# Attention stage: QKV projection, its PSUM evacuation and the row statistics rescheduled within each iteration

A Trainium2 kernel in raw Bass, reviewed for correctness before it was run.

## The reference

~~~python
import numpy as np
import jax
import jax.numpy as jnp
def _softmax(x, axis=-1):
    return jax.nn.softmax(x, axis=axis)
def _gelu(x):
    return jax.nn.gelu(x, approximate=True)
def _silu(x):
    return jax.nn.silu(x)
def _sigmoid(x):
    return jax.nn.sigmoid(x)
def _layernorm(x, axis=-1, eps=1e-05):
    m = jnp.mean(x, axis=axis, keepdims=True)
    v = jnp.var(x, axis=axis, keepdims=True)
    return (x - m) / jnp.sqrt(v + eps)
def _scatter_add(tgt, idx, src, axis=0):
    return tgt.at[idx].add(src)
def _segment_sum(src, seg, n):
    return jax.ops.segment_sum(src, seg, n)
kernel_name = 'mk_audio_tower_d1_tok_audfeat768_r4_e4d5e6'
def setup_inputs(seed: int=0):
    np.random.seed(seed)
    _w = jnp.asarray
    def _rec_inputs():
        import jax
        import jax.numpy as jnp
        _rk = jax.random.key(seed)
        x = -4.65018e-05 + 0.999886 * jax.random.normal(jax.random.fold_in(_rk, 1), (128, 256, 192), jnp.float32)
        return x
    x = _rec_inputs()
    def _L0_tok_setup():
        import jax, jax.numpy as jnp
        import numpy as np
        key = jax.random.key(seed)
        ks = jax.random.split(key, 8)
        B, S, TD, DM = (16, 1024, 192, 192)
        s = 0.02
        return {'text_embeddings': jax.random.normal(ks[0], (B, S, TD), jnp.float32), 'W_w': jax.random.normal(ks[1], (DM, TD), jnp.float32) * s, 'W_b': jax.random.normal(ks[2], (DM,), jnp.float32) * s, 'b': jnp.zeros((DM,), jnp.float32), 'V_w': jax.random.normal(ks[3], (1, DM), jnp.float32) * s, 'V_b': jax.random.normal(ks[4], (1,), jnp.float32) * s, 'P_w': jax.random.normal(ks[5], (DM, TD), jnp.float32) * s, 'P_b': jax.random.normal(ks[6], (DM,), jnp.float32) * s, 'patch_len': 4, 'stride': 2}
    _L0_tok_all = _L0_tok_setup()
    _L0_tok_in = {k: v for k, v in _L0_tok_all.items() if k in ('W_w', 'W_b', 'b', 'V_w', 'V_b', 'P_w', 'P_b')}
    del _L0_tok_all
    def _L0_attn_setup():
        import jax, jax.numpy as jnp
        import numpy as np
        NUM_HEADS = 8
        def _attn(q, k, v, scale):
            a = jax.nn.softmax(jnp.einsum('bhqd,bhkd->bhqk', q, k) * scale, axis=-1)
            return jnp.einsum('bhqk,bhkd->bhqd', a, v)
        key = jax.random.key(seed)
        k1, k2, k3 = jax.random.split(key, 3)
        B, N, C = (8, 256, 192)
        x = jax.random.normal(k1, (B, N, C), dtype=jnp.float32)
        w_qkv = jax.random.normal(k2, (3 * C, C), dtype=jnp.float32) * 0.02
        w_proj = jax.random.normal(k3, (C, C), dtype=jnp.float32) * 0.02
        b_proj = jnp.zeros((C,), dtype=jnp.float32)
        return {'x': x, 'w_qkv': w_qkv, 'w_proj': w_proj, 'b_proj': b_proj}
    _L0_attn_all = _L0_attn_setup()
    _L0_attn_in = {k: v for k, v in _L0_attn_all.items() if k in ('w_qkv', 'w_proj', 'b_proj')}
    del _L0_attn_all
    def _L0_ffn_setup():
        import jax, jax.numpy as jnp
        import numpy as np
        DIM = 192
        HIDDEN = 192
        NUM_EXPERTS = 4
        B, S = (16, 512)
        key = jax.random.key(seed)
        ks = jax.random.split(key, 7)
        sd = 1.0 / np.sqrt(DIM)
        sh = 1.0 / np.sqrt(HIDDEN)
        return {'x': jax.random.normal(ks[0], (B, S, DIM), dtype=jnp.float32), 'router_w': jax.random.uniform(ks[1], (DIM, NUM_EXPERTS), jnp.float32, -sd, sd), 'router_b': jax.random.uniform(ks[2], (NUM_EXPERTS,), jnp.float32, -sd, sd), 'w1': jax.random.uniform(ks[3], (NUM_EXPERTS, DIM, HIDDEN), jnp.float32, -sd, sd), 'b1': jax.random.uniform(ks[4], (NUM_EXPERTS, HIDDEN), jnp.float32, -sd, sd), 'w2': jax.random.uniform(ks[5], (NUM_EXPERTS, HIDDEN, DIM), jnp.float32, -sd, sd), 'b2': jax.random.uniform(ks[6], (NUM_EXPERTS, DIM), jnp.float32, -sd, sd)}
    _L0_ffn_all = _L0_ffn_setup()
    _L0_ffn_in = {k: v for k, v in _L0_ffn_all.items() if k in ('router_w', 'router_b', 'w1', 'b1', 'w2', 'b2')}
    del _L0_ffn_all
    return {'x': x, 'L0_tok_W_w': _L0_tok_in['W_w'], 'L0_tok_W_b': _L0_tok_in['W_b'], 'L0_tok_b': _L0_tok_in['b'], 'L0_tok_V_w': _L0_tok_in['V_w'], 'L0_tok_V_b': _L0_tok_in['V_b'], 'L0_tok_P_w': _L0_tok_in['P_w'], 'L0_tok_P_b': _L0_tok_in['P_b'], 'L0_attn_w_qkv': _L0_attn_in['w_qkv'], 'L0_attn_w_proj': _L0_attn_in['w_proj'], 'L0_attn_b_proj': _L0_attn_in['b_proj'], 'L0_ffn_router_w': _L0_ffn_in['router_w'], 'L0_ffn_router_b': _L0_ffn_in['router_b'], 'L0_ffn_w1': _L0_ffn_in['w1'], 'L0_ffn_b1': _L0_ffn_in['b1'], 'L0_ffn_w2': _L0_ffn_in['w2'], 'L0_ffn_b2': _L0_ffn_in['b2']}
def reference(x, L0_tok_W_w, L0_tok_W_b, L0_tok_b, L0_tok_V_w, L0_tok_V_b, L0_tok_P_w, L0_tok_P_b, L0_attn_w_qkv, L0_attn_w_proj, L0_attn_b_proj, L0_ffn_router_w, L0_ffn_router_b, L0_ffn_w1, L0_ffn_b1, L0_ffn_w2, L0_ffn_b2):
    import jax
    import jax.numpy as jnp
    def _L0_tok_ref(text_embeddings, W_w, W_b, b, V_w, V_b, P_w, P_b, patch_len, stride):
        import jax, jax.numpy as jnp
        import numpy as np
        B, S, TD = text_embeddings.shape
        A = jnp.tanh(jnp.einsum('bst,dt->bsd', text_embeddings, W_w) + W_b + b)
        scores = jnp.einsum('bsd,od->bso', A, V_w)[..., 0] + V_b[0]
        starts = jnp.arange(0, S - patch_len + 1, stride)
        idx = starts[:, None] + jnp.arange(patch_len)
        sw = scores[:, idx]
        w = jax.nn.softmax(sw, axis=-1)
        xw = text_embeddings[:, idx]
        attended = jnp.einsum('bpl,bplt->bpt', w, xw)
        return jnp.einsum('bpt,dt->bpd', attended, P_w) + P_b
    def _L0_attn_ref(x, w_qkv, w_proj, b_proj):
        import jax, jax.numpy as jnp
        import numpy as np
        NUM_HEADS = 8
        def _attn(q, k, v, scale):
            a = jax.nn.softmax(jnp.einsum('bhqd,bhkd->bhqk', q, k) * scale, axis=-1)
            return jnp.einsum('bhqk,bhkd->bhqd', a, v)
        B, N, C = x.shape
        H = NUM_HEADS
        hd = C // H
        g = hd // 3
        scale = hd ** (-0.5)
        qkv = (x @ w_qkv.T).reshape(B, N, 3, H, hd).transpose(2, 0, 3, 1, 4)
        q, k, v = (qkv[0], qkv[1], qkv[2])
        q3, q4, q5 = (q[..., :g], q[..., g:2 * g], q[..., 2 * g:])
        k3, k4, k5 = (k[..., :g], k[..., g:2 * g], k[..., 2 * g:])
        v3, v4, v5 = (v[..., :g], v[..., g:2 * g], v[..., 2 * g:])
        def merge(o):
            return o.transpose(0, 2, 1, 3).reshape(B, N, C // 3)
        x3 = merge(_attn(q4, jnp.concatenate([k3, k4], axis=2), jnp.concatenate([v3, v4], axis=2), scale))
        x4 = merge(_attn(q5, jnp.concatenate([k3, k5], axis=2), jnp.concatenate([v3, v5], axis=2), scale))
        x5 = merge(_attn(q5, jnp.concatenate([k4, k5], axis=2), jnp.concatenate([v4, v5], axis=2), scale))
        out = jnp.concatenate([x3, x4, x5], axis=2)
        return out @ w_proj.T + b_proj
    def _L0_ffn_ref(x, router_w, router_b, w1, b1, w2, b2):
        import jax, jax.numpy as jnp
        import numpy as np
        DIM = 192
        HIDDEN = 192
        NUM_EXPERTS = 4
        B, S = (16, 512)
        logits = jnp.einsum('bsd,de->bse', x, router_w) + router_b
        probs = jax.nn.softmax(logits, axis=-1)
        idx = jnp.argmax(probs, axis=-1)
        dispatch = jax.nn.one_hot(idx, NUM_EXPERTS, dtype=x.dtype)
        h = jnp.einsum('bsd,edh->besh', x, w1) + b1[None, :, None, :]
        h = jax.nn.gelu(h, approximate=False)
        y = jnp.einsum('besh,ehd->besd', h, w2) + b2[None, :, None, :]
        out = jnp.einsum('besd,bse->bsd', y, dispatch)
        out = out + x
        return out
    h = _L0_tok_ref(x, L0_tok_W_w, L0_tok_W_b, L0_tok_b, L0_tok_V_w, L0_tok_V_b, L0_tok_P_w, L0_tok_P_b, 4, 2)
    h = h + _L0_attn_ref(_layernorm(h, axis=-1), L0_attn_w_qkv, L0_attn_w_proj, L0_attn_b_proj)
    h = h + _L0_ffn_ref(_layernorm(h, axis=-1), L0_ffn_router_w, L0_ffn_router_b, L0_ffn_w1, L0_ffn_b1, L0_ffn_w2, L0_ffn_b2)
    return h
_drawn_inputs = setup_inputs
def setup_inputs(seed=0):
    import zlib
    import numpy as np
    out = dict(_drawn_inputs(seed))
    spreads = {'L0_tok_b': (0.0, 2.0), 'L0_attn_b_proj': (0.0, 0.1)}
    factors = {'L0_tok_W_b': 43.384, 'L0_ffn_b1': 4.532}
    for name, (base, spread) in spreads.items():
        noise = np.random.default_rng([zlib.crc32(name.encode()), seed]).standard_normal(out[name].shape)
        drawn = base * np.exp(spread * noise) if base else spread * noise
        out[name] = jnp.asarray(drawn.astype(out[name].dtype))
    for name, factor in factors.items():
        out[name] = (out[name] * factor).astype(out[name].dtype)
    return out
~~~

## The kernel before

This version passed the check below.

Parts that the change does not touch are left out, as marked.

~~~python
import numpy as np
import concourse.bass as bass
from concourse import mybir
from contextlib import ExitStack
F32 = mybir.dt.float32
F16 = mybir.dt.float16
BF16 = mybir.dt.bfloat16
ALU = mybir.AluOpType
ACT = mybir.ActivationFunctionType
AX = mybir.AxisListType
C = 192
CA, CB = 128, 64
NT = 128
NP = 127
NS = 112
S = 256
HEADS, GRP, QUAD = 8, 2, 4
G8 = C // HEADS // 3
SCALE = float(C // HEADS) ** -0.5
EPS = 1e-5
NE = 4
HID = 192
HCH = NE * HID // 128
FAR = 2.0 ** 15
G = 4
SPLITS = (("wqkv", 512), ("wproj", C), ("wrouter", NE), ("w1", NE * HID))
# ... lines 27 to 32 left out
def tokenize(nc, t, dram, NB):
    NG = NB // G
    with ExitStack() as ctx:
        sb = lambda name, shape, dt=F32: ctx.enter_context(nc.sbuf_tensor(name, shape, dt))
        ps = lambda name, shape, dt=F32: ctx.enter_context(nc.psum_tensor(name, shape, dt))
        sem = lambda name: ctx.enter_context(nc.semaphore(name))
# ... lines 39 to 88 left out
        def _(sp):
            xt_d = dram["xt"]
            def load_xt(g, par):
                if within(g, NG):
                    sp.wait_ge(pool_split, seen(g * 4 - 4))
                    for dst, lo, hi in ((xt_a[:, par], 0, CA), (xt_b[0:CB, par], CA, C), (xt_b[CB:128, par], CA, C)):
                        src = xt_d[bass.ds(g, 1), :, lo:hi, :].rearrange("g b c s -> c (g b) s")
                        sp.dma_start(dst, src).then_inc(xt_in[par], 16)
            for dst, src in ((wtf[0][:, :], dram["wt"][0:128, :]), (wtf[1][:, :], dram["wt"][128:256, :]),
# ... lines 98 to 154 left out
        def _(act):
# ... lines 156 to 165 left out
            def body(i, par, half):
                for k in range(G):
# ... lines 168 to 177 left out
                    if within(u, NB):
                        act.wait_ge(pe_h, seen(u + 1))
                        nc.scalar.activation(t.h[:, bass.ds(u * C, C)], ph[1 - two][:, 0:C], ACT.Copy).then_inc(act_h, 1)
                    if k == 1 and within(i - 1, NG):
                        act.wait_ge(dve_shifted, seen(i))
# ... lines 183 to 185 left out
        def _(dve):
# ... lines 187 to 261 left out
            def body(i, par, half):
                for k in range(G):
# ... lines 264 to 288 left out
                    if within(u, NB):
                        dve.wait_ge(act_h, seen(u + 1))
                        nc.vector.bn_stats(t.stats[:, bass.ds(u * 6, 6)], t.h[:, bass.ds(u * C, C)]).then_inc(dve_stats, 1)
                    if isinstance(i, int) and 2 <= n < 12:
                        later_weights(n - 2)
# ... lines 294 to 355 left out
def norm_terms(nc, t, NB, name):
    with ExitStack() as ctx:
        sb = lambda n, shape: ctx.enter_context(nc.sbuf_tensor(name + n, shape, F32))
        step, var_made, root_made = (ctx.enter_context(nc.semaphore(name + n)) for n in ("step", "var_made", "root_made"))
        mean, gap, sq, var, root, near = (sb(x, [128, NB]) for x in ("mean", "gap", "sq", "var", "root", "near"))
        st = t.stats[:, 0:6 * NB].rearrange("p (b s) -> p b s", s=6)
        block = ctx.enter_context(nc.Block())
        @block.vector
# ... lines 364 to 390 left out
def attend(nc, t, NB):
    with ExitStack() as ctx:
        sb = lambda name, shape, dt=F32: ctx.enter_context(nc.sbuf_tensor(name, shape, dt))
        ps = lambda name, shape, dt=F32: ctx.enter_context(nc.psum_tensor(name, shape, dt))
        sem = lambda name: ctx.enter_context(nc.semaphore(name))
        U = 4
        NQ, NK = 3 * HEADS, 3 * HEADS
# ... lines 398 to 436 left out
        pe_half = [sem(f"pe_half{u}") for u in range(4)]
        pe_s1 = [sem(f"pe_s1{u}") for u in range(4)]
        pe_s0 = [sem(f"pe_s0{u}") for u in range(4)]
        act_e5, act_e1, act_e0 = ([sem(f"act_e{n}{u}") for u in range(4)] for n in (5, 1, 0))
        pe_pv = sem("pe_pv")
        act_ot, pe_on, dve_inv, dve_att = sem("act_ot"), sem("pe_on"), sem("dve_inv"), sem("dve_att")
        pe_proj, dve_h = sem("pe_proj"), sem("dve_h")
        block = ctx.enter_context(nc.Block())
        def loop(eng, body):
            for i in range(-4, 3):
                body(i, i % U)
            rounds = (NB - 7) // U
            with eng.Fori(0, rounds) as j:
                for r in range(U):
                    body(j * U + (3 + r), (3 + r) % U)
            for i in range(3 + U * rounds, NB + 3):
                body(i, i % U)
        @block.sync
        def _(sp):
            def ready(signal, count):
                sp.wait_ge(signal, count)
                sp.sem_inc(sp_ready, 1)
            def body(i, r):
                if within(i + 3, NB):
                    ready(pool_x, seen(i + 4))
                    if within(i + 2, NB):
                        ready(pe_qkv, seen(i + 3))
                    sp.dma_start_transpose(xt[:, :, :], hx[:, (r + 1) % 2, :]).then_inc(dma_x, 16)
                if within(i + 2, NB):
                    if within(i, NB):
                        ready(pe_ma[1], seen(2 * (i + 1)))
                        ready(pe_mb[1], seen(i + 1))
                    if within(i - 2, NB):
                        ready(pe_s0[3], seen(i - 1))
                    ready(pool_k, seen(i + 3))
                    sp.dma_start_transpose(kt[:, (r + 2) % U].rearrange("p k g n -> p (k g) n"), qk[:, r % 2, K0:K0 + 768]).then_inc(dma_k, 16)
                    ready(pool_q, seen(i + 3))
                    sp.dma_start_transpose(qt[:, r % 2].rearrange("p k g n -> p (k g) n"), qk[:, r % 2, 0:512]).then_inc(dma_q, 16)
                if within(i - 2, NB):
                    ready(pool_y, seen(i - 1))
                    if within(i - 3, NB):
                        ready(pe_proj, seen(i - 2))
                    sp.dma_start_transpose(yt[:, :, :], ay[:, :]).then_inc(dma_y, 16)
                if within(i + 1, NB):
                    ready(dve_min, seen(i + 2))
                    ready(pool_q5, seen(i + 2))
                    if within(i - 1, NB):
                        ready(pe_s0[3], seen(i))
                    sp.dma_start_transpose(qm[:, (r + 1) % 2].rearrange("p v g n -> p (v g) n"), qk[:, (r + 1) % 2, 0:768]).then_inc(dma_qm, 16)
            loop(sp, body)
        def z_reader(i, use):
            while not isinstance(i, int) or i >= -4:
                i, use = (i, 0) if use else (i - 1, 1)
                if use == 0 and within(i + 3, NB):
                    return act_v, i + 4
                if use == 1 and within(i - 2, NB):
                    return dve_h, i - 1
            return consts, 0
        @block.tensor
        def _(pe):
            full = lambda j: slice(32 * j, 32 * j + 32)
            short = lambda j: slice(32 * j, 32 * j + 24)
            def products(i, r, u):
                g, lo = u // 2, 2 * (u % 2)
                ahead, gm = (1, 1) if u < 2 else (2, 0)
                bm, rk, rq = i + ahead, (r + ahead) % U, (r + ahead) % 2
                a, b, c, d = lo, lo + 1, 2 - lo, 3 - lo
                fourth, fifth = (c, d) if u < 2 else (d, c)
                has_s, has_m = within(i, NB), within(bm, NB)
                def score(o, j, kind, versions, half=g):
                    return nc.tensor.matmul(o, kt[full(j), r, kind, half, :], qm[full(j), r % 2, versions, half, :],
                                            start=True, stop=True, skip_group_check=True)
                def maximum(o, j, kind, cols, half=gm):
                    return nc.tensor.matmul(o, qt[short(j), rq, kind, half, :], kt[short(j), rk, cols, half, :],
                                            start=True, stop=True, skip_group_check=True)
                def large(do):
                    if do:
                        if u == 2:
                            pe.wait_ge(dma_k, seen(16 * (bm + 1)))
                            pe.wait_ge(dma_q, seen(16 * (bm + 1)))
                        pe.wait_ge(dve_ma[u - 1], seen(i + 2 if u < 3 else i + 3))
                        maximum(p_ma[:, 0:3, :], c, 1, slice(0, 3)).then_inc(pe_ma[u], 1)
                        maximum(p_ma[:, 4:7, :], d, 1, slice(0, 3)).then_inc(pe_ma[u], 1)
                def odd(do):
                    if do:
                        score(p_s[1][:, 2:4, :], b, 1, slice(0, 3, 2)).then_inc(pe_s1[u], 1)
                    if do:
                        pe.wait_ge(act_e5[u - 1] if u else act_e5[3], seen(i + 1 if u else i))
                        score(p_s5[:, 0:2, :], fifth, 2, slice(1, 3), 0)
                        score(p_s5[:, 2:4, :], fifth, 2, slice(1, 3), 1).then_inc(pe_half[u], 1)
                if has_s:
                    if u == 0:
                        pe.wait_ge(dma_qm, seen(16 * (i + 1)))
                    pe.wait_ge(act_e1[u - 1] if u else act_e1[3], seen(i + 1 if u else i))
                    score(p_s[1][:, 0:2, :], b, 0, slice(0, 2))
                if u == 2:
                    odd(has_s)
                    large(has_m)
                else:
                    large(has_m)
                    odd(has_s)
                if has_s:
                    pe.wait_ge(act_e0[u - 1] if u else act_e0[3], seen(i + 1 if u else i))
                    score(p_s[0][:, 0:2, :], a, 0, slice(0, 2))
                    score(p_s[0][:, 2:4, :], a, 1, slice(0, 3, 2)).then_inc(pe_s0[u], 1)
                if has_m:
                    pe.wait_ge(dve_mb[u - 1], seen(i + 2 if u < 3 else i + 3))
                    maximum(p_mb[:, 0:2, :], fourth, 0, slice(0, 2), 0)
                    maximum(p_mb[:, 2:4, :], fourth, 0, slice(0, 2), 1).then_inc(pe_mb[u], 1)
            def rows(o, x, name, bias=None):
                wa, wl, wb, wbl = t.split[name]
                nc.tensor.matmul(o, x[:, 0, :], wa[:, :], start=True, stop=False)
                nc.tensor.matmul(o, x[:, 0, :], wl[:, :], start=False, stop=False)
                nc.tensor.matmul(o, x[:, 1, :], wb[:, :], start=False, stop=False)
                nc.tensor.matmul(o, x[:, 1, :], wbl[:, :], start=False, stop=False)
                if bias is not None:
                    nc.tensor.matmul(o, ones16[:, :], bias[:, :], start=False, stop=False)
                return nc.tensor.matmul(o, x[:, 2, :], t.third[name][:, :], start=False, stop=True)
            def qkv_begin(i):
                wa, wl, wb, wbl = t.split["wqkv"]
                if within(i + 3, NB):
                    pe.wait_ge(dma_x, seen(16 * (i + 4)))
                    pe.wait_ge(*z_reader(i, 0))
                    nc.tensor.matmul(p_z[:, :], xt[:, 0, :], wa[:, :], start=True, stop=False)
                    nc.tensor.matmul(p_z[:, :], xt[:, 0, :], wl[:, :], start=False, stop=False)
                    nc.tensor.matmul(p_z[:, :], xt[:, 1, :], wb[:, :], start=False, stop=False)
            def qkv_end(i):
                if within(i + 3, NB):
                    nc.tensor.matmul(p_z[:, :], xt[:, 1, :], t.split["wqkv"][3][:, :], start=False, stop=False)
                    nc.tensor.matmul(p_z[:, :], xt[:, 2, :], t.third["wqkv"][:, :], start=False, stop=True).then_inc(pe_qkv, 1)
            def proj(i):
                if within(i - 2, NB):
                    pe.wait_ge(dma_y, seen(16 * (i - 1)))
                    pe.wait_ge(*z_reader(i, 1))
                    rows(p_z[:, 0:C], yt, "wproj", t.bproj).then_inc(pe_proj, 1)
            def outputs(b, r, g, kind):
                if within(b, NB):
                    if kind == 0:
                        pe.wait_ge(act_e0[2 * g + 1], seen(b + 1))
                        if g == 0:
                            pe.wait_ge(act_v, seen(b + 1))
                            pe.wait_ge(dve_att, seen(b))
                    if kind == 2 and g == 0:
                        pe.wait_ge(act_e5[3], seen(b + 1))
                    blocks = (slice(0, 2), slice(0, 3, 2), slice(1, 3))[kind]
                    for j in range(QUAD):
                        src = kind * 256 + 64 * j + 16 * g
                        last = nc.tensor.matmul(p_o[32 * j:32 * j + 32, blocks, :], vn[0:NP, r, src:src + 32],
                                                probs[0:NP, r % 2, QUAD * g + j, kind * 256:(kind + 1) * 256]
                                                .rearrange("p (x q) -> p x q", x=2),
                                                start=(kind == 0 and g == 0), stop=(kind == 2 and g == 1), skip_group_check=True)
                    if kind == 2 and g == 1:
                        last.then_inc(pe_pv, 1)
            def outputs_t(i):
                if within(i - 1, NB):
                    pe.wait_ge(act_ot, seen(i))
                    for x in range(3):
                        last = nc.tensor.transpose(p_o[:, x, :], ot[:, x, :], t.ident[:, :])
                    last.then_inc(pe_on, 1)
            def body(i, r):
                before = (r - 1) % U
                if isinstance(i, int) and i == -2:
                    pe.wait_ge(consts, 3)
                products(i, r, 0)
                outputs(i - 1, before, 0, 2)
                outputs(i - 1, before, 1, 0)
                products(i, r, 1)
                outputs(i - 1, before, 1, 1)
                outputs(i - 1, before, 1, 2)
                qkv_begin(i)
                products(i, r, 2)
                qkv_end(i)
                outputs_t(i)
                products(i, r, 3)
                proj(i)
                outputs(i, r, 0, 0)
                outputs(i, r, 0, 1)
            loop(pe, body)
        @block.scalar
        def _(act):
            def exponentials(i, r, u):
                if within(i, NB):
                    h = 2 * u
                    act.wait_ge(pe_s1[u], seen(i + 1))
                    nc.scalar.activation(probs[:, r % 2, h + 1, 0:512], p_s[1][:, :, :].rearrange("p x n -> p (x n)"), ACT.Exp,
                                         scale=SCALE).then_inc(act_e1[u], 1)
                    act.wait_ge(pe_half[u], seen(i + 1))
                    fifth = (3, 1, 2, 0)[u]
                    nc.scalar.activation(probs[:, r % 2, fifth:HEADS:QUAD, 512:768],
                                         p_s5[:, :, :].rearrange("p (h x) n -> p h (x n)", h=2), ACT.Exp, scale=SCALE).then_inc(act_e5[u], 1)
                    act.wait_ge(pe_s0[u], seen(i + 1))
                    nc.scalar.activation(probs[:, r % 2, h, 0:512], p_s[0][:, :, :].rearrange("p x n -> p (x n)"), ACT.Exp,
                                         scale=SCALE).then_inc(act_e0[u], 1)
            def body(i, r):
                exponentials(i, r, 0)
                exponentials(i, r, 1)
                if within(i - 1, NB):
                    act.wait_ge(pe_pv, seen(i))
                    nc.scalar.activation(ot[:, :, :], p_o[:, 0:3, :], ACT.Copy).then_inc(act_ot, 1)
                exponentials(i, r, 2)
                if within(i + 3, NB):
                    act.wait_ge(pe_qkv, seen(i + 4))
                    if isinstance(i, int) and i == -3:
                        act.wait_ge(consts, 3)
                    if within(i + 2, NB):
                        act.wait_ge(pool_q, seen(i + 3))
                    nc.scalar.activation(raw[:, :, :].rearrange("p s d -> p (s d)"), p_z[:, 0:320], ACT.Copy).then_inc(act_qk, 1)
                    nc.scalar.activation(vn[:, (r + 3) % U, :].rearrange("p (s d) -> p s d", d=32)[:, :, 0:G8],
                                         p_z[:, 320:512].rearrange("p (s d) -> p s d", d=G8), ACT.Copy).then_inc(act_v, 1)
                exponentials(i, r, 3)
            loop(act, body)
        @block.vector
        def _(dve):
            nc.vector.memset(qk[:, :, :].rearrange("p m n -> p (m n)"), 0.0)
            nc.vector.memset(vn[:, :, :].rearrange("p m n -> p (m n)"), 0.0).then_inc(zeros, 1)
            nc.vector.memset(ones16[:, :], 1.0).then_inc(consts, 1)
            dve.wait_ge(zeros, 1)
            for ring in range(2):
                last = nc.vector.memset(slots(ring, K0, NK)[:, :, 24:25], 1.0)
            last.then_inc(consts, 1)
            nc.vector.memset(vn[:, :, :].rearrange("p m (s d) -> p (m s) d", d=32)[:, :, G8:G8 + 1], 1.0).then_inc(consts, 1)
            def maxima(i, r, u):
                bm, pair = (i + 1, 2 + (1 - u)) if u < 2 else (i + 2, 1 - (u - 2))
                fourth = (2, 0, 3, 1)[u]
                q = (r + 1) % 2 if u < 2 else r % 2
                if within(bm, NB):
                    dve.wait_ge(pe_ma[u], seen(2 * (bm + 1)))
                    nc.vector.tensor_reduce(top[:, q, 6 * pair:6 * pair + 6].rearrange("p (e k) -> p e k", e=2),
                                            p_ma[:, :, :].rearrange("p (e k) n -> p e k n", e=2)[:, :, 0:3, 0:NP],
                                            AX.X, ALU.max, negate=True).then_inc(dve_ma[u], 1)
                    dve.wait_ge(pe_mb[u], seen(bm + 1))
                    nc.vector.tensor_reduce(top[:, q, 24 + 4 * fourth:28 + 4 * fourth], p_mb[:, :, 0:NP], AX.X, ALU.max, negate=True)\
                        .then_inc(dve_mb[u], 1)
            def body(i, r):
                maxima(i, r, 0)
                if within(i - 3, NB):
                    dve.wait_ge(dve_h, seen(i - 2))
                    nc.vector.bn_stats(t.stats[:, bass.ds((i - 3) * 6, 6)], t.h[:, bass.ds((i - 3) * C, C)])
                maxima(i, r, 1)
                if within(i + 1, NB):
                    dve.wait_ge(dve_mb[1], seen(i + 2))
                    got = top[:, (r + 1) % 2]
                    of5 = got[:, 0:24].rearrange("p (h k) -> p k h", k=3)
                    of4 = got[:, 24:40].rearrange("p (j g k) -> p k g j", g=2, k=2)
                    low = slots((r + 1) % 2, 0, NQ)[:, :, 24].rearrange("p (x h) -> p x h", x=3)
                    nc.vector.tensor_tensor(low[:, 0].rearrange("p (g j) -> p g j", g=2), of4[:, 0], of4[:, 1], ALU.min)
                    nc.vector.tensor_tensor(low[:, 1:3], of5[:, 0:2], of5[:, 2:3].broadcast_to([128, 2, HEADS]), ALU.min).then_inc(dve_min, 1)
                maxima(i, r, 2)
                if within(i - 1, NB):
                    dve.wait_ge(pe_on, seen(i))
                    on = p_o[:, 0:3, :].rearrange("p x (h d) -> p x h d", d=16)
                    nc.vector.reciprocal(inv[:, :, :], on[:, :, :, G8]).then_inc(dve_inv, 1)
                    dve.wait_ge(dve_inv, seen(i))
                    dve.wait_ge(pool_y, seen(i - 1))
                    nc.vector.tensor_tensor(att[:, :].rearrange("p (x h d) -> p x h d", x=3, d=G8), on[:, :, :, 0:G8],
                                            inv[:, :, :].unsqueeze(3).broadcast_to([128, 3, HEADS, G8]), ALU.mult).then_inc(dve_att, 1)
                maxima(i, r, 3)
                if within(i - 2, NB):
                    b = i - 2
                    dve.wait_ge(pe_proj, seen(b + 1))
                    nc.vector.tensor_tensor(t.h[:, bass.ds(b * C, C)], p_z[:, 0:C], t.h[:, bass.ds(b * C, C)], ALU.add).then_inc(dve_h, 1)
            loop(dve, body)
        @block.gpsimd
        def _(pool):
            nc.gpsimd.memset(one[:, :], 1.0)
            def halves(i, r):
                ring, both = (r + 1) % 2, 2 * HEADS
                q, k = slots(ring, 0, NQ), slots(ring, K0, NK)
                twice = lambda v, n: v.unsqueeze(2).broadcast_to([128, n, 2, G8])
                times = lambda n: one[:, :].unsqueeze(2).unsqueeze(3).broadcast_to([128, n, 2, G8])
                pool.wait_ge(act_qk, seen(i + 4))
                if isinstance(i, int) and i == -3:
                    pool.wait_ge(consts, 3)
                if within(i + 1, NB):
                    pool.wait_ge(dma_k, seen(16 * (i + 2)))
                nc.gpsimd.tensor_tensor(k[:, :, 0:16].rearrange("p s (z d) -> p s z d", z=2), twice(raw[:, both:, :], NK), times(NK), ALU.mult)\
                    .then_inc(pool_khigh, 1)
                pool.wait_ge(pool_khigh, seen(i + 4))
                nc.gpsimd.tensor_tensor(k[:, :, 16:24], raw[:, both:, :], k[:, :, 0:8], ALU.subtract).then_inc(pool_k, 1)
                if within(i + 1, NB):
                    pool.wait_ge(dma_qm, seen(16 * (i + 2)))
                nc.gpsimd.tensor_tensor(q[:, 0:both, :].rearrange("p s (z d) -> p s z d", z=2)[:, :, :, 0:G8],
                                        twice(raw[:, 0:both, :], both), times(both), ALU.mult).then_inc(pool_qhigh, 1)
                pool.wait_ge(pool_qhigh, seen(i + 4))
                nc.gpsimd.tensor_tensor(q[:, 0:both, 8:16], raw[:, 0:both, :], q[:, 0:both, 0:8], ALU.subtract).then_inc(pool_q, 1)
                pool.wait_ge(pool_q, seen(i + 4))
                nc.gpsimd.tensor_tensor(q[:, both:NQ, 0:24], q[:, HEADS:both, 0:24],
                                        one[:, :].unsqueeze(2).broadcast_to([128, HEADS, 24]), ALU.mult).then_inc(pool_q5, 1)
            def body(i, r):
                if within(i + 4, NB):
                    b = i + 4
                    nc.gpsimd.tensor_tensor(scaled[:, :], t.h[:, bass.ds(b * C, C)], t.rstd[:, bass.ds(b, 1)].broadcast_to([128, C]), ALU.mult)
                    nc.gpsimd.tensor_copy(moved[:, :], t.shift[:, bass.ds(b, 1)]).then_inc(pool_scaled, 1)
                    pool.wait_ge(pool_scaled, seen(b + 1))
                    nc.gpsimd.tensor_tensor(hn[:, :], scaled[:, :], moved[:, :].broadcast_to([128, C]), ALU.add)
                    if within(i + 2, NB):
                        pool.wait_ge(dma_x, seen(16 * (i + 3)))
                    nc.gpsimd.tensor_tensor(hx[:, r % 2, 0:C], scaled[:, :], moved[:, :].broadcast_to([128, C]), ALU.add).then_inc(pool_xhi, 1)
                    pool.wait_ge(pool_xhi, seen(b + 1))
                    nc.gpsimd.tensor_tensor(hx[:, r % 2, C:2 * C], hn[:, :], hx[:, r % 2, 0:C], ALU.subtract).then_inc(pool_x, 1)
                if within(i + 3, NB):
                    halves(i, r)
                if within(i - 1, NB):
                    pool.wait_ge(dve_att, seen(i))
                    if within(i - 2, NB):
                        pool.wait_ge(dma_y, seen(16 * (i - 1)))
                    nc.gpsimd.tensor_tensor(ay[:, 0:C], att[:, :], one[:, :].broadcast_to([128, C]), ALU.mult).then_inc(pool_yhi, 1)
                    pool.wait_ge(pool_yhi, seen(i))
                    nc.gpsimd.tensor_tensor(ay[:, C:2 * C], att[:, :], ay[:, 0:C], ALU.subtract).then_inc(pool_y, 1)
            loop(pool, body)
def feed_forward(nc, t, dram, NB):
    NG = NB // G
    NW = G * NT
    U = 4
    with ExitStack() as ctx:
        sb = lambda name, shape, dt=F32: ctx.enter_context(nc.sbuf_tensor(name, shape, dt))
        ps = lambda name, shape, dt=F32: ctx.enter_context(nc.psum_tensor(name, shape, dt))
        sem = lambda name: ctx.enter_context(nc.semaphore(name))
        hn = sb("f_hn", [128, 2, C])
        hx = sb("f_hx", [128, 2, G, 2 * C], F16)
        xt = sb("f_xt", [128, U, G, 3, 128], F16)
        res = sb("f_res", [128, U, G, C])
        pk = sb("f_pk", [128, U, G, 128], F16)
        pkt = sb("f_pkt", [128, 2, G, 128], F16)
        logit = sb("logit", [128, G, NE])
        top = sb("top", [128, G])
        ranked = sb("ranked", [128, G, NE])
        best = sb("best", [128, G])
        gel = sb("gel", [128, 2, NW])
        ghi = sb("gel_hi", [128, 3, NW], F16)
        glo = sb("gel_lo", [128, 3, NW], F16)
        out_sb = sb("out_sb", [128, 2, G, C])
        one = sb("f_one", [128, 1])
        p_log = ps("f_log", [128, G, NE])
        p_w = [ps(f"f_w{i}", [128, 512]) for i in range(3)]
        p_y = [ps(f"f_y{i}", [128, 512]) for i in range(G)]
        act_ln, pool_hi, pool_x, consts = sem("f_act_ln"), sem("f_pool_hi"), sem("f_pool_x"), sem("f_consts")
        dve_x = sem("f_dve_x")
        dma_x, dma_pk, sp_ready = sem("f_dma_x"), sem("f_dma_pk"), sem("f_sp_ready")
        pe_log = sem("f_pe_log")
        steps = [sem(f"f_pick{k}") for k in range(6)]
        dve_pick = sem("f_dve_pick")
        pe_w = [sem(f"f_pe_w{c}") for c in range(HCH)]
        act_g = [sem(f"f_act_g{c}") for c in range(HCH)]
        act_hi = [sem(f"f_act_hi{c}") for c in range(HCH)]
        dve_lo = [sem(f"f_dve_lo{c}") for c in range(HCH)]
        pe_w2 = [sem(f"f_pe_w2{c}") for c in range(HCH - 1)]
        pe_y, dve_y = sem("f_pe_y"), sem("f_dve_y")
        stored = [sem("stored_even"), sem("stored_odd")]
        block = ctx.enter_context(nc.Block())
        def loop(eng, body):
            for i in range(-2, 3):
                body(i, i % U, (i - 1) // 2)
            rounds = (NG - 5) // U
            with eng.Fori(0, rounds) as j:
                for r in range(U):
                    body(j * U + (3 + r), (3 + r) % U, j * 2 + (2 + r) // 2)
            for i in range(3 + U * rounds, NG + 1):
                body(i, i % U, (i - 1) // 2)
        @block.sync
        def _(sp):
            def ready(signal, count):
                sp.wait_ge(signal, count)
                sp.sem_inc(sp_ready, 1)
            def turn_x(i, r):
                if within(i + 2, NG):
                    ready(pool_x, seen((i + 3) * G))
                    if isinstance(i, int) and i < 0:
                        ready(dve_x, (i + 3) * 2 * G)
                    if isinstance(i, int) and i == -1:
                        ready(dma_x, 16)
                    if within(i - 2, NG):
                        ready(pe_w[HCH - 1], seen(i - 1))
                    sp.dma_start_transpose(xt[:, (r + 2) % U].rearrange("p g k n -> p (g k) n"),
                                           hx[:, r % 2].rearrange("p g n -> p (g n)")).then_inc(dma_x, 16)
            def body(i, r, half):
                if isinstance(i, int) and i < 0:
                    turn_x(i, r)
                if within(i - 1, NG):
                    ready(dve_y, seen(i * G))
                    for lo, hi in ((0, NS), (NS, NP)):
                        dst = dram["out"][bass.ds(i - 1, 1), :, lo:hi, :].rearrange("g b p d -> p (g b) d")
                        sp.dma_start(dst, out_sb[lo:hi, (r - 1) % 2, :, :]).then_inc(stored[(r - 1) % 2], 16)
                if within(i + 1, NG):
                    ready(dve_pick, seen(i + 2))
                    ready(pool_x, seen((i + 2) * G))
                    if within(i - 1, NG):
                        ready(pe_w[HCH - 1], seen(i))
                        ready(pe_w2[0], seen(i))
                    sp.dma_start_transpose(pkt[:, (r + 1) % 2], pk[:, (r + 1) % U].rearrange("p g n -> p (g n)")).then_inc(dma_pk, 16)
                if not isinstance(i, int) or i >= 0:
                    turn_x(i, r)
            loop(sp, body)
            for par in range(2):
                sp.wait_ge(stored[par], 32 * ((NG + 1 - par) // 2))
        @block.tensor
        def _(pe):
            (wa, wal, wb, wbl), wc = t.split["w1"], t.third["w1"]
            (ra, ral, rb, rbl), rc = t.split["wrouter"], t.third["wrouter"]
            def router(i, r):
                if within(i + 1, NG):
                    pe.wait_ge(dma_x, seen(16 * (i + 2)))
                    pe.wait_ge(steps[0], seen(i + 1))
                    for k in range(G):
                        x = xt[:, (r + 1) % U, k]
                        o = p_log[:, k, :]
                        nc.tensor.matmul(o, x[:, 0, :], ra[:, :], start=True, stop=False)
                        nc.tensor.matmul(o, x[:, 0, :], ral[:, :], start=False, stop=False)
                        nc.tensor.matmul(o, x[:, 1, :], rb[:, :], start=False, stop=False)
                        nc.tensor.matmul(o, x[:, 1, :], rbl[:, :], start=False, stop=False)
                        last = nc.tensor.matmul(o, x[:, 2, :], rc[:, :], start=False, stop=True)
                    last.then_inc(pe_log, 1)
            def up(i, r, c):
                if within(i, NG):
                    if c == 0:
                        pe.wait_ge(dma_x, seen(16 * (i + 1)))
                        pe.wait_ge(dma_pk, seen(16 * (i + 1)))
                    if c >= 3:
# ... lines 855 to 890 left out
        def _(act):
            def norm(i, k):
                n = (i + 2) * G + k
                if within(i + 2, NG):
                    act.wait_ge(pool_x, seen(n - 1))
                    if isinstance(n, int) and n < 2 * G + 2:
                        act.wait_ge(dve_x, seen(2 * n - 2))
                    nc.scalar.activation(hn[:, k % 2, :], t.h[:, bass.ds(n * C, C)], ACT.Identity,
                                         scale=t.rstd[:, bass.ds(n, 1)], bias=t.shift[:, bass.ds(n, 1)]).then_inc(act_ln, 1)
            def body(i, r, half):
                for c in range(HCH):
# ... lines 902 to 985 left out
        def _(pool):
            pool.wait_ge(consts, 1)
            def body(i, r, half):
# ... lines 989 to 993 left out
                for k in range(G):
# ... lines 995 to 1003 left out
                    if not first:
                        nc.gpsimd.tensor_tensor(x[:, 0:C], hn[:, k % 2, :], one[:, :].broadcast_to([128, C]), ALU.mult).then_inc(pool_hi, 1)
                    nc.gpsimd.tensor_tensor(res[:, ring, k, :], t.h[:, bass.ds(n * C, C)], hn[:, k % 2, :], ALU.add)
                    last = nc.gpsimd.tensor_tensor(pk[:, ring, k, 0:CB], hn[:, k % 2, CA:C], one[:, :].broadcast_to([128, CB]), ALU.mult)
                    if first:
# ... lines 1009 to 1013 left out
def audio_tower(nc, dram, NB):
    t = Tensors()
    with ExitStack() as ctx:
        sb = lambda name, shape, dt=F32: ctx.enter_context(nc.sbuf_tensor(name, shape, dt))
        t.h = sb("h", [128, NB * C])
        t.stats = sb("stats", [128, NB * 6])
        t.rstd = sb("rstd", [128, NB])
        t.shift = sb("shift", [128, NB])
# ... lines 1022 to 1031 left out
        with ExitStack() as first:
            own = lambda name, shape: first.enter_context(nc.sbuf_tensor(name, shape, F32))
            t.below, t.above = own("below", [128, 128]), own("above", [128, 128])
            half = lambda name, shape: first.enter_context(nc.sbuf_tensor(name, shape, F16))
# ... lines 1036 to 1042 left out
def kernel(x, L0_tok_W_w, L0_tok_W_b, L0_tok_b, L0_tok_V_w, L0_tok_V_b, L0_tok_P_w, L0_tok_P_b,
# ... lines 1044 to 1048 left out
    NB = x.shape[0]
# ... lines 1050 to 1076 left out
    dram = {n: nc.dram_tensor("in_" + n, a.shape, mybir.dt.from_np(a.dtype), kind="ExternalInput").ap() for n, a in arr.items()}
    dram["out"] = nc.dram_tensor("out", (NB // G, G, NP, C), F32, kind="ExternalOutput").ap()
# ... lines 1079 to 1082 left out
~~~

## The change

The attention stage runs a software pipeline in which every engine works on several blocks per iteration. The change finishes the QKV projection of block i+3 in one piece before the third group of score products. The scalar engine then evacuates it before the third group of exponentials, so the gpsimd engine can begin splitting q and k earlier. On the vector engine `bn_stats` moves behind the minimum that feeds the `qm` transpose, which takes it off the path to that transpose.

~~~diff
--- before.py
+++ after.py
@@ -603,10 +603,10 @@
                 products(i, r, 1)
                 outputs(i - 1, before, 1, 1)
                 outputs(i - 1, before, 1, 2)
                 qkv_begin(i)
+                qkv_end(i)
                 products(i, r, 2)
-                qkv_end(i)
                 outputs_t(i)
                 products(i, r, 3)
                 proj(i)
                 outputs(i, r, 0, 0)
@@ -632,9 +632,8 @@
                 exponentials(i, r, 1)
                 if within(i - 1, NB):
                     act.wait_ge(pe_pv, seen(i))
                     nc.scalar.activation(ot[:, :, :], p_o[:, 0:3, :], ACT.Copy).then_inc(act_ot, 1)
-                exponentials(i, r, 2)
                 if within(i + 3, NB):
                     act.wait_ge(pe_qkv, seen(i + 4))
                     if isinstance(i, int) and i == -3:
                         act.wait_ge(consts, 3)
@@ -642,8 +641,9 @@
                         act.wait_ge(pool_q, seen(i + 3))
                     nc.scalar.activation(raw[:, :, :].rearrange("p s d -> p (s d)"), p_z[:, 0:320], ACT.Copy).then_inc(act_qk, 1)
                     nc.scalar.activation(vn[:, (r + 3) % U, :].rearrange("p (s d) -> p s d", d=32)[:, :, 0:G8],
                                          p_z[:, 320:512].rearrange("p (s d) -> p s d", d=G8), ACT.Copy).then_inc(act_v, 1)
+                exponentials(i, r, 2)
                 exponentials(i, r, 3)
             loop(act, body)
         @block.vector
         def _(dve):
@@ -668,11 +668,8 @@
                     nc.vector.tensor_reduce(top[:, q, 24 + 4 * fourth:28 + 4 * fourth], p_mb[:, :, 0:NP], AX.X, ALU.max, negate=True)\
                         .then_inc(dve_mb[u], 1)
             def body(i, r):
                 maxima(i, r, 0)
-                if within(i - 3, NB):
-                    dve.wait_ge(dve_h, seen(i - 2))
-                    nc.vector.bn_stats(t.stats[:, bass.ds((i - 3) * 6, 6)], t.h[:, bass.ds((i - 3) * C, C)])
                 maxima(i, r, 1)
                 if within(i + 1, NB):
                     dve.wait_ge(dve_mb[1], seen(i + 2))
                     got = top[:, (r + 1) % 2]
@@ -680,8 +677,11 @@
                     of4 = got[:, 24:40].rearrange("p (j g k) -> p k g j", g=2, k=2)
                     low = slots((r + 1) % 2, 0, NQ)[:, :, 24].rearrange("p (x h) -> p x h", x=3)
                     nc.vector.tensor_tensor(low[:, 0].rearrange("p (g j) -> p g j", g=2), of4[:, 0], of4[:, 1], ALU.min)
                     nc.vector.tensor_tensor(low[:, 1:3], of5[:, 0:2], of5[:, 2:3].broadcast_to([128, 2, HEADS]), ALU.min).then_inc(dve_min, 1)
+                if within(i - 3, NB):
+                    dve.wait_ge(dve_h, seen(i - 2))
+                    nc.vector.bn_stats(t.stats[:, bass.ds((i - 3) * 6, 6)], t.h[:, bass.ds((i - 3) * C, C)])
                 maxima(i, r, 2)
                 if within(i - 1, NB):
                     dve.wait_ge(pe_on, seen(i))
                     on = p_o[:, 0:3, :].rearrange("p x (h d) -> p x h d", d=16)
~~~

## The check

The check is the build for the chip, then a run in the instruction-level simulator with its race detector on. The run must end, and the outputs must be finite and agree with the reference within bounds. The ways it can end:

A. it passes
B. a data race: two accesses to the same memory (SBUF, PSUM or DRAM) that nothing orders, a PSUM bank conflict among them
C. a semaphore race: a wait that different increments can meet, or an increment or clear that is not ordered with a wait and can change what the wait sees
D. deadlock or hang: instructions wait on each other for ever, whether the build finds the cycle, the simulator stops, or the run times out
E. NaN or inf turns up in an output or on the way
F. wrong values: finite, but they differ from the reference by more than the check allows
G. a read of memory that was never written or still holds another tile's data, or an access out of bounds
H. the build refuses the kernel: no space, an operand or instruction that the hardware rules do not allow, or a check of the builder such as low-precision accumulation
I. the chip stops the program with an error

## The review, before the run

**What moved.** `qkv_end(i)` fires `pe_qkv` = i+4 before `products(i, r, 2)` instead of after it. The ACT evacuation (`act_qk`, `act_v`) comes before `exponentials(i, r, 2)`. DVE's `bn_stats` follows `dve_min`.

**Deadlock.** ACT iteration i now waits for `pe_qkv` i+4 and `pool_q` i+3 before the third exponentials. The first needs `dma_x` 16(i+4), the first DMA of sync iteration i. The second comes from gpsimd iteration i-1, which needs the `dma_qm` of sync iteration i-1 and so PE products 0 and 1 of iteration i-1. Neither needs PE products 2 of iteration i. No cycle.

**p_z.** `qkv_begin` waits for the previous reader through `z_reader(i, 0)`, and `proj` waits for `act_v` i+4. The accumulation group is now contiguous. Safe.

**vn and raw.** `vn[(r+3) % U]` replaces block i-1. Its last readers precede `pe_pv` = i, which ACT still waits for. `raw` is still guarded by `pool_q` i+3. Safe.

**bn_stats.** It reads `t.h` after `dve_h` i-2 from its own engine's previous iteration and touches nothing the minima write. The last iteration, NB+2, still issues it. Safe.

**xt, qm, yt and their semaphores.** Each DMA is issued only after a signal that follows the wait on its predecessor: `pe_qkv` i+3 for `dma_x`, `dve_min` i+2 for `dma_qm`, `pe_proj` i-2 for `dma_y`. Safe.

**kt, qt and qk bytes.** `kt` reuse is held by `pe_s0[3]` and `qt` reuse by `pe_ma[1]`/`pe_mb[1]`. The `qk` K half is held by gpsimd's `dma_k` wait. The q half is held by `dma_qm`, whose `dve_min` follows the PE's `dma_q` wait. With exact semaphore counts the data is ordered.

**The dma_k and dma_q counts: least trusted.** All iterations share one semaphore for each. The PE waits only in products 2: `pe.wait_ge(dma_k, seen(16 * (bm + 1)))` with bm = i+2, and the same for `dma_q`. The sync engine never waits for its own previous K or Q transpose.

Before the change, `pe_qkv` i+3 came after products 2 of PE iteration i-1, which had waited for `dma_k` and `dma_q` at 16(i+2). The sync wait `ready(pe_qkv, seen(i + 3))` therefore proved the previous transposes complete. A second route ran through `act_qk`, which used to follow the third exponentials. The change removes both.

What sync iteration i knows now before it issues `dma_k`:
- `pe_qkv` i+3: PE iteration i-1 only up to `qkv_end`, whose newest K wait is 16(i+1).
- `pe_ma[1]`, `pe_mb[1]`: products 1 of PE iteration i-1, earlier still.
- `pool_k` i+3: gpsimd iteration i-1, which waited for `dma_k` 16(i+1).
- `dve_min` i+1, from sync iteration i-1: also only products 1.

None covers 16(i+2). Already at i = -1, sync sees `pe_qkv` 2 and `pool_k` 2 and issues block 1's K transpose. Nothing proves block 0's has landed. The PE wait for 16 in iteration -2 can then be met by 8 increments of each transfer. `dma_q` has the same gap at i = -1, since `pool_q` 2 comes from gpsimd iteration -2, which skips its `dma_qm` wait.

Same-queue issue does not repair this. The Trainium skill's page "DMA: Bandwidth & Descriptors" says completion is not FIFO per issuing engine, and that two in-flight DMAs sharing a semaphore can satisfy a wait early.

The kernel respects that rule elsewhere. `feed_forward` has `ready(dma_x, 16)` at i == -1, where the two transposes use different `hx` and `xt` slots and only the semaphore is shared. `xt_in[par]` and `stored` are split by parity.

In practice the earlier transpose probably lands first, so the values could come out right. A detector working from ordering would still report the unordered increment. The remaining doubt is whether it treats one queue's completions as ordered.

A 0.19, B 0.06, C 0.69, D 0.02, E 0.005, F 0.02, G 0.005, H 0.005, I 0.005.

Forecast: C

## The result

The version failed with a semaphore race.

~~~text
SemaphoreRace: SP (I-2135) increments semaphore 146:dma_k from 16 to 32 and is not ordered after PE (I-2494)'s wait for it >= 16, which can be met by SP (I-2124) (incremented it to 16) and also by this update: on hardware the wait may pass after either.
~~~

## The repair

A later version passed the same check. Against the failing version:

~~~diff
--- before.py
+++ after.py
@@ -457,18 +457,20 @@
                 sp.wait_ge(signal, count)
                 sp.sem_inc(sp_ready, 1)
             def body(i, r):
                 if within(i + 3, NB):
                     ready(pool_x, seen(i + 4))
                     if within(i + 2, NB):
                         ready(pe_qkv, seen(i + 3))
                     sp.dma_start_transpose(xt[:, :, :], hx[:, (r + 1) % 2, :]).then_inc(dma_x, 16)
                 if within(i + 2, NB):
+                    if within(i + 1, NB):
+                        ready(pe_ma[2], seen(2 * (i + 2)))
                     if within(i, NB):
                         ready(pe_ma[1], seen(2 * (i + 1)))
                         ready(pe_mb[1], seen(i + 1))
                     if within(i - 2, NB):
                         ready(pe_s0[3], seen(i - 1))
                     ready(pool_k, seen(i + 3))
                     sp.dma_start_transpose(kt[:, (r + 2) % U].rearrange("p k g n -> p (k g) n"), qk[:, r % 2, K0:K0 + 768]).then_inc(dma_k, 16)
                     ready(pool_q, seen(i + 3))
                     sp.dma_start_transpose(qt[:, r % 2].rearrange("p k g n -> p (k g) n"), qk[:, r % 2, 0:512]).then_inc(dma_q, 16)
@@ -514,19 +516,18 @@
                         if u == 2:
                             pe.wait_ge(dma_k, seen(16 * (bm + 1)))
                             pe.wait_ge(dma_q, seen(16 * (bm + 1)))
                         pe.wait_ge(dve_ma[u - 1], seen(i + 2 if u < 3 else i + 3))
                         maximum(p_ma[:, 0:3, :], c, 1, slice(0, 3)).then_inc(pe_ma[u], 1)
                         maximum(p_ma[:, 4:7, :], d, 1, slice(0, 3)).then_inc(pe_ma[u], 1)
                 def odd(do):
                     if do:
                         score(p_s[1][:, 2:4, :], b, 1, slice(0, 3, 2)).then_inc(pe_s1[u], 1)
-                    if do:
                         pe.wait_ge(act_e5[u - 1] if u else act_e5[3], seen(i + 1 if u else i))
                         score(p_s5[:, 0:2, :], fifth, 2, slice(1, 3), 0)
                         score(p_s5[:, 2:4, :], fifth, 2, slice(1, 3), 1).then_inc(pe_half[u], 1)
                 if has_s:
                     if u == 0:
                         pe.wait_ge(dma_qm, seen(16 * (i + 1)))
                     pe.wait_ge(act_e1[u - 1] if u else act_e1[3], seen(i + 1 if u else i))
                     score(p_s[1][:, 0:2, :], b, 0, slice(0, 2))
                 if u == 2:
~~~

## Which parts matter

Each of these was run through the same check:

- only the part of the repair at lines 466 to 466 (from `if within(i, NB):`) of the failing version: passed the check
- only the part of the repair at lines 523 to 523 (from `if do:`) of the failing version: failed with a semaphore race, as before

## Why

**Where the tool's numbers sit.** The definitions of `within` and `seen` are in left-out lines. They are read here as a range test and a plain count, which fits the tool text.

`dma_k` rises by 16 for each K transpose on the sync engine. The guard `if within(i + 2, NB):` first holds at i = -2, so block 0's transpose brings the count to 16. Block 1's transpose, at i = -1, brings it from 16 to 32. The PE waits for `dma_k` only in `large`, at u == 2, with `pe.wait_ge(dma_k, seen(16 * (bm + 1)))` and bm = i + 2. Its wait for 16 is therefore bm = 0, in PE iteration -2. That is the pair in the message: an increment from 16 to 32, and a PE wait for `>= 16` that it is not ordered after.

**The order that was lost.** At i = -1, before its K transpose, the sync engine runs `ready(pe_qkv, seen(i + 3))`, a wait for `pe_qkv` at 2. PE iteration -2 raises it to 2 in `qkv_end(i)`.

- Before the change, `qkv_end(i)` stood after `products(i, r, 2)`. Reaching 2 meant that the PE had already passed its wait for `dma_k` 16.
- After the change, `qkv_end(i)` stands before `products(i, r, 2)`, so `pe_qkv` can reach 2 while that wait is still ahead.

The other sync waits do not replace it. `ready(pe_ma[1], ...)` and `ready(pe_mb[1], ...)` sit under `within(i, NB)`, which is false at i = -1. In later trips they prove only products 1. `pool_k` at 2 comes from gpsimd iteration -2, whose `dma_k` wait is skipped because `within(i + 1, NB)` is false there.

In steady state a second route was lost as well. The Q and K evacuation on ACT used to follow `exponentials(i, r, 2)`, which waits for `pe_s0[2]`, signalled after the wait in `large`. In the prologue trip that the tool names, that route never existed, because the exponentials need `within(i, NB)`.

With nothing ordering their completions, both transposes can be in flight on one semaphore, and partial increments from each can add up to 16.

**The repair.** The curing lines are `if within(i + 1, NB):` and `ready(pe_ma[2], seen(2 * (i + 2)))`. The signal `pe_ma[2]` gains 2 in each PE iteration with a block to process, from the two `maximum` products in `large`. Those products come after the waits on both `dma_k` and `dma_q`. After PE iteration i-1 the count is 2(i+2), and the PE has passed both waits at 16(i+2).

The sync engine now issues block i+2's transposes only after that. At i = -1 it waits for `pe_ma[2]` at 2. No later increment can then help meet an earlier wait, so this is a real cure: the previous K and Q transposes have landed before the next ones start.

Those lines alone passed. Removing the second `if do:` in `odd` changes no behaviour, and alone it failed as before. The moved `bn_stats`, the ACT reordering and the early `qkv_end` all remain in the passing version.

**Not settled.** The tool printed only `dma_k`. By the code `dma_q` had the same gap at i = -1, but no run isolates it. Putting `qkv_end(i)` back after `products(i, r, 2)`, with the rest of the change kept, is not run.

## On a chip

The fault could do harm on a chip: the Trainium skill's page "DMA: Bandwidth & Descriptors" describes a wait passing early when two DMAs in flight share one semaphore, with stale data observed on trn2. Here the PE could read `kt` or `qt` before the transpose has landed. No chip run is shown, so how often this would happen, and how far the outputs would move, is open.

## The review in hindsight

The review was right in letter, semaphore and trip. The deciding step was to ask, for each wait that the sync engine makes before a K transpose, how far it proves the PE to have come: "PE iteration i-1 only up to `qkv_end`, whose newest K wait is 16(i+1)", against the 16(i+2) that was needed. It then counted the first case, "sync sees `pe_qkv` 2 and `pool_k` 2 and issues block 1's K transpose", which is the pair in the tool's message. It kept data order apart from count order, which is why safe-looking buffers did not close the question. The `ready(dma_x, 16)` guard in `feed_forward` was good supporting evidence.

There is one small flaw. "A second route ran through `act_qk`" holds only once `exponentials` runs; at i = -1 on the sync engine, the trip it counted, that route was absent before the change too.

## What to carry to other kernels

When a signal moves earlier in an engine's program, list every wait that used to stand before it: each consumer of the signal may have relied on those waits too, and not only on the data the signal names. For a semaphore shared by successive DMAs, check that each DMA which an earlier wait does not count is issued only after something proves that this wait has passed or that its total has landed. Count the first trips separately, since guards that hold in steady state may be skipped there. Safe buffers do not settle this, because the count itself can race.
